# A change to a kernel

A Trainium2 kernel in Tile for eight cores. Each change is traced through the code before it is run; then its result is given, and at the end why.

## The inputs

From the reference program:

~~~python
kernel_name = 'mk_decoder_postln_d1_seqx_r8_4e7def'
~~~

The reference program's inputs, by name, type and shape, before any split over the cores:

~~~text
x: bfloat16 [128, 64, 128]
ctx_1024: bfloat16 [128, 64, 128]
L0_attn_Wq: bfloat16 [128, 128]
L0_attn_bq: bfloat16 [128]
L0_attn_Wk: bfloat16 [128, 128]
L0_attn_bk: bfloat16 [128]
L0_attn_Wv: bfloat16 [128, 128]
L0_attn_bv: bfloat16 [128]
L0_attn_Wg: bfloat16 [128, 128]
L0_attn_bg: bfloat16 [128]
L0_attn_Wo: bfloat16 [128, 128]
L0_attn_bo: bfloat16 [128]
L0_attn_gamma: bfloat16 [128]
L0_attn_beta: bfloat16 [128]
L0_xattn_wq_w: bfloat16 [128, 128]
L0_xattn_wq_b: bfloat16 [128]
L0_xattn_wk_w: bfloat16 [128, 128]
L0_xattn_wk_b: bfloat16 [128]
L0_xattn_wv_w: bfloat16 [128, 128]
L0_xattn_wv_b: bfloat16 [128]
L0_xattn_wo_w: bfloat16 [128, 128]
L0_xattn_wo_b: bfloat16 [128]
L0_ffn_w_qkv: bfloat16 [128, 384]
L0_ffn_w_o: bfloat16 [128, 128]
L0_ffn_g1: bfloat16 [128]
L0_ffn_b1: bfloat16 [128]
L0_ffn_wg: bfloat16 [128, 8]
L0_ffn_w1: bfloat16 [8, 128, 512]
L0_ffn_bb1: bfloat16 [8, 512]
L0_ffn_w2: bfloat16 [8, 512, 128]
L0_ffn_bb2: bfloat16 [8, 128]
L0_ffn_g2: bfloat16 [128]
L0_ffn_b2: bfloat16 [128]
~~~

## The kernel

This version passes the check below.

~~~python
import math
import ml_dtypes
import numpy as np
from concourse import mybir
BF = mybir.dt.bfloat16
F32 = mybir.dt.float32
ACTF = mybir.ActivationFunctionType
ALU = mybir.AluOpType
AX = mybir.AxisListType
NT = 1024
RS8 = 1.0 / math.sqrt(8.0)
NS = 4
W = NT // NS
NB = 16 // NS
NTI = 8 // NS
NG = 4 // NS
OFFS = [0, 5, 10, 15]
LNEXP = "natural_log_exp_and_others"
GELU = "gelu_apprx_tanh_and_others"
def input_shard_spec():
    ax = ("core_a", "core_b", "hbm")
    return {"x": (ax, None, None), "ctx_1024": (ax, None, None)}
def tables():
    p = np.arange(128)
    q = np.arange(64)
    ident = np.eye(128)
    cen = np.eye(128) - 1.0 / 128
    ones = np.full((128, 128), 1.0 / 128)
    one1 = np.ones((128, 64))
    cmask = (q[None, :] >= (p % 64)[:, None]).astype(np.float64)
    cb = np.concatenate([ident, cen, ones, one1, cmask], axis=1).astype(ml_dtypes.bfloat16)
    maskj = ((p[:, None] % 32) // 8 == np.arange(4)[None, :]).astype(np.float64)
    d = q[None, :] - (p % 64)[:, None]
    ret = np.where(d >= 0, np.power(0.99, np.maximum(d, 0)) * RS8, 0.0)
    eps = np.full((128, 1), 1e-5)
    cf = np.concatenate([maskj, ret, eps], axis=1).astype(np.float32)
    return cb, cf
def kernel(tc, ins, outs):
    nc = tc.nc
    cb_np, cf_np = tables()
    cb_d = nc.inline_tensor(cb_np, name="cb_tab")
    cf_d = nc.inline_tensor(cf_np, name="cf_tab")
    V, S, T, G, SP = nc.vector, nc.scalar, nc.tensor, nc.gpsimd, nc.sync
    with (
        tc.sbuf_pool(name="const", bufs=1) as cp,
        tc.sbuf_pool(name="act", bufs=1) as ap_,
        tc.sbuf_pool(name="work", bufs=2) as wp,
    ):
        def after(inst, earlier):
            for e in earlier:
                tc.add_manual_dep(inst, e.name, mybir.DependencyInfo(mybir.DependencyClass.NoSync, mybir.DependencyReason.DATA), reason="order")
        acts = []
        def table(name):
            i = S.preload_act_table_set(name)
            after(getattr(i, "ins", i), acts)
            acts.clear()
            return getattr(i, "ins", i)
        def actq(**kw):
            i = S.activation(**kw)
            acts.append(getattr(i, "ins", i))
            return acts[-1]
        S.preload_act_table_set("sigmoid_and_others")
        xin = ap_.tile([128, 8, 128], BF, name="xin")
        cin = ap_.tile([128, 8, 128], BF, name="cin")
        cb = cp.tile([128, cb_np.shape[1]], BF, name="cb")
        cf = cp.tile([128, cf_np.shape[1]], F32, name="cf")
        xv = ins["x"].rearrange("b s d -> (b s) d").rearrange("(t p) d -> p t d", p=128)
        cv = ins["ctx_1024"].rearrange("b s d -> (b s) d").rearrange("(t p) d -> p t d", p=128)
        def wload(eng, key, shape=None, src=None, name=None):
            a = ins[key]
            t = cp.tile(shape or list(a.shape), BF, name=name or key)
            eng.dma_start(out=t[:], in_=src if src is not None else a[:, :])
            return t
        vec1 = ["L0_attn_bv", "L0_attn_bg", "L0_attn_bk", "L0_attn_bq", "L0_attn_gamma", "L0_attn_beta", "L0_attn_bo"]
        vec2 = ["L0_xattn_wq_b", "L0_xattn_wk_b", "L0_xattn_wv_b", "L0_xattn_wo_b", "L0_ffn_g1", "L0_ffn_b1"]
        rows1 = cp.tile([32, 128], BF, name="rows1")
        rows2 = cp.tile([32, 128], BF, name="rows2")
        SP.dma_start(out=xin[:, 0:4, :], in_=xv[:, 0:4, :])
        S.dma_start(out=cb[:], in_=cb_d[:, :])
        SP.dma_start(out=xin[:, 4:8, :], in_=xv[:, 4:8, :])
        wk = wload(S, "L0_attn_Wk")
        wq = wload(SP, "L0_attn_Wq")
        S.dma_start(out=cf[:], in_=cf_d[:, :])
        wv = wload(SP, "L0_attn_Wv")
        wg = wload(S, "L0_attn_Wg")
        for i, v in enumerate(vec1):
            G.dma_start(out=rows1[i:i + 1, :], in_=ins[v].rearrange("(o d) -> o d", o=1))
        x_wk = wload(SP, "L0_xattn_wk_w")
        x_wv = wload(SP, "L0_xattn_wv_w")
        SP.dma_start(out=cin[:], in_=cv)
        wo = wload(SP, "L0_attn_Wo")
        x_wq = wload(SP, "L0_xattn_wq_w")
        x_wo = wload(SP, "L0_xattn_wo_w")
        for i, v in enumerate(vec2):
            G.dma_start(out=rows2[i:i + 1, :], in_=ins[v].rearrange("(o d) -> o d", o=1))
        f_qkv = wload(SP, "L0_ffn_w_qkv")
        f_wo = wload(SP, "L0_ffn_w_o")
        f_wg = wload(SP, "L0_ffn_wg")
        f_bb2 = wload(SP, "L0_ffn_bb2")
        f_bb1 = wload(SP, "L0_ffn_bb1")
        w1 = wload(SP, "L0_ffn_w1", [128, 8, 512], ins["L0_ffn_w1"].rearrange("e d f -> d e f"))
        w2 = wload(SP, "L0_ffn_w2", [128, 8, 4, 128], ins["L0_ffn_w2"].rearrange("e (p c) d -> p e c d", c=4))
        g2b = cp.tile([128, 128], BF, name="g2b")
        b2b = cp.tile([128, 128], BF, name="b2b")
        for t, k in ((g2b, "L0_ffn_g2"), (b2b, "L0_ffn_b2")):
            SP.dma_start(out=t[:], in_=ins[k][:].partition_broadcast(128))
        ID = cb[:, 0:128]
        CEN = cb[:, 128:256]
        ONE = cb[:, 256:384]
        ONE1 = cb[0:1, 384:448]
        MSK = cb[:, 448:512]
        MJ = [cf[:, j:j + 1] for j in range(4)]
        RET = cf[:, 4:68]
        EPS = cf[:, 68:69]
        vx1 = ap_.tile([128, 16, 8, 32], BF, name="vx1")
        vx2 = ap_.tile([128, 16, 8, 18], BF, name="vx2")
        vx3 = ap_.tile([128, 16, 8, 18], BF, name="vx3")
        V.memset(vx1[:], 0.0)
        for v in (vx2, vx3):
            V.memset(v[:], 0.0)
            for h2 in range(2):
                G.memset(v[64 * h2:64 * h2 + 64, :, :, 9 * h2 + 8:9 * h2 + 9], 1.0)
        mhalf = cp.tile([128, 8], F32, name="mhalf")
        V.memset(mhalf[:], -0.5)
        psum = tc.psum_pool(name="psA", bufs=3)
        pp = psum.__enter__()
        def mi(n=512, dt=F32):
            return pp.tile([128, n], dt, name="mi", tag="mi", bufs=3)
        def zct():
            return pp.tile([128, W], F32, name="zc", tag="zc", bufs=2)
        def sc():
            return pp.tile([128, 512], F32, name="sc", tag="sc", bufs=3)
        def big(name):
            return ap_.tile([128, NT], BF, name=name)
        xT, cT, qT, kT, k2T, oT, x1T, x2T, gT, nT, hT = [
            big(n) for n in ("xT", "cT", "qT", "kT", "k2T", "oT", "x1T", "x2T", "gT", "nT", "hT")]
        qm = ap_.tile([128, 4, NT], BF, name="qm")
        pT = ap_.tile([128, 8, NT], BF, name="pT")
        osb = ap_.tile([128, 8, 128], BF, name="osb")
        rall = ap_.tile([128, 8, 32], F32, name="rall")
        cols1 = cp.tile([128, 32], F32, name="cols1")
        cols2 = cp.tile([128, 32], F32, name="cols2")
        colsb = cp.tile([128, 2, 32], BF, name="colsb")
        bb1c = cp.tile([128, 4, 8], F32, name="bb1c")
        cbias = cp.tile([128, 2], F32, name="cbias")
        woc = cp.tile([128, 128], BF, name="woc")
        fwoc = cp.tile([128, 128], BF, name="fwoc")
        xw = {n: cp.tile([128, 128], BF, name="xw" + n) for n in "qkvo"}
        def col(v):
            if v in vec1:
                i = vec1.index(v)
                return cols1[:, i:i + 1]
            i = vec2.index(v)
            return cols2[:, i:i + 1]
        def colb(v):
            if v in vec1:
                i = vec1.index(v)
                return colsb[:, 0, i:i + 1]
            i = vec2.index(v)
            return colsb[:, 1, i:i + 1]
        def hs(st):
            return slice(st * W, st * W + W)
        def h5(hf):
            return slice(hf * 512, hf * 512 + 512)
        def transpose_in(src, dst, st, ev):
            pt = mi(1024, BF)
            for t in range(NTI):
                T.transpose(pt[:, t * 128:(t + 1) * 128], src[:, st * NTI + t, :], ID)
            ev(dst[:, hs(st)], pt[:, 0:W])
        def vcopy(o, i):
            V.tensor_copy(out=o, in_=i)
        def scopy(o, i):
            S.activation(out=o, in_=i, func=ACTF.Copy)
        def proj(lhsT, rhsT, st):
            pt = mi()
            T.matmul(pt[:, 0:W], lhsT=lhsT, rhs=rhsT[:, hs(st)], start=True, stop=True)
            return pt[:, 0:W]
        def vadd(dst, pt, st, bias):
            if bias is None:
                V.tensor_copy(out=dst[:, hs(st)], in_=pt)
            else:
                V.tensor_scalar(out=dst[:, hs(st)], in0=pt, scalar1=bias, scalar2=None, op0=ALU.add)
        def qmask(st):
            for j in range(4):
                V.tensor_scalar(out=qm[:, j, hs(st)], in0=qT[:, hs(st)], scalar1=MJ[j], scalar2=None, op0=ALU.mult)
        def vproj(srcT, wvt, st, brow=None):
            pt = mi()
            pv = pt[:, 0:W].rearrange("p (b x) -> p b x", b=NB)
            wr = wvt.rearrange("p (a h e) -> p a h e", h=2, e=8)
            if brow is not None:
                br = brow.rearrange("p (a h e) -> p a h e", h=2, e=8)
                for h2 in range(2):
                    T.matmul(pv[64 * h2:64 * h2 + 64].rearrange("p b (a e) -> p b a e", e=8), lhsT=ONE1,
                             rhs=br[:, :, h2, :].unsqueeze(1).to_broadcast([1, NB, 8, 8]),
                             start=True, stop=False, tile_position=(0, 64 * h2))
            for h2 in range(2):
                for bi in range(NB):
                    b = st * NB + bi
                    T.matmul(pv[64 * h2:64 * h2 + 64, bi, :], lhsT=srcT[:, b * 64:b * 64 + 64],
                             rhs=wr[:, :, h2, :], start=brow is None, stop=brow is None or bi == NB - 1, tile_position=(0, 64 * h2))
            return pt[:, 0:W]
        def vevac(pt, vx, st, w, engs):
            pv = pt.rearrange("p (b a e) -> p b a e", b=NB, a=8)
            for h2 in range(2):
                r = slice(64 * h2, 64 * h2 + 64)
                engs[h2](vx[r, st * NB:st * NB + NB, :, h2 * w:h2 * w + 8], pv[r])
        def scores(kT_, g4, g):
            pt = sc()
            r = slice(32 * g, 32 * g + 32)
            pv = pt[:].rearrange("p (jj b q) -> p jj b q", jj=2, b=4)
            for bi in range(4):
                b = g4 * 4 + bi
                cs = slice(b * 64, b * 64 + 64)
                for h2 in range(2):
                    T.matmul(pv[64 * h2:64 * h2 + 64, :, bi, :], lhsT=kT_[r, cs], rhs=qm[r, h2::2, cs],
                             start=True, stop=True, tile_position=(32 * g, 64 * h2))
            return pt
        def pdst(g4, g):
            return pT[:, 2 * g:2 * g + 2, g4 * 256:(g4 + 1) * 256]
        def ln_tail(zc, bias, dst, st):
            sq = wp.tile([128, W], BF, name=f"sq{st}")
            if bias is None:
                S.activation(out=sq[:], in_=zc[:], func=ACTF.Square)
            else:
                S.activation(out=sq[:], in_=zc[:], func=ACTF.Square, bias=bias)
            yield
            pv = mi()
            T.matmul(pv[:, 0:W], lhsT=ONE, rhs=sq[:], start=True, stop=True)
            lnv = wp.tile([128, W], F32, name=f"lnv{st}")
            S.activation(out=lnv[:], in_=pv[:, 0:W], func=ACTF.Ln, bias=EPS)
            yield
            rs = wp.tile([128, W], F32, name=f"rs{st}")
            S.activation(out=rs[:], in_=lnv[:], func=ACTF.Exp, scale=-0.5)
            yield
            if bias is None:
                V.tensor_tensor(out=dst[:, hs(st)], in0=zc[:], in1=rs[:], op=ALU.mult)
            else:
                V.scalar_tensor_tensor(out=dst[:, hs(st)], in0=zc[:], scalar=bias, in1=rs[:], op0=ALU.add, op1=ALU.mult)
            yield
        def prep1():
            pr = mi(1024, BF)
            T.transpose(pr[:, 0:len(vec1)], rows1[0:len(vec1), :], ID[0:len(vec1), 0:len(vec1)])
            V.tensor_copy(out=cols1[:, 0:len(vec1)], in_=pr[:, 0:len(vec1)])
            V.tensor_copy(out=colsb[:, 0, 0:len(vec1)], in_=pr[:, 0:len(vec1)])
        def prep_k():
            for nm, src in (("k", x_wk), ("v", x_wv)):
                pt = mi()
                T.matmul(pt[:, 0:128], lhsT=src[:], rhs=ID, start=True, stop=True)
                S.activation(out=xw[nm][:], in_=pt[:, 0:128], func=ACTF.Copy)
            pr = mi(1024, BF)
            T.transpose(pr[:, 0:len(vec2)], rows2[0:len(vec2), :], ID[0:len(vec2), 0:len(vec2)])
            V.tensor_copy(out=cols2[:, 0:len(vec2)], in_=pr[:, 0:len(vec2)])
            V.tensor_copy(out=colsb[:, 1, 0:len(vec2)], in_=pr[:, 0:len(vec2)])
        def center(src, dst):
            sm = cp.tile([128, 1], F32, name="sm", tag="sm", bufs=2)
            V.tensor_reduce(out=sm[:], in_=src[:], axis=AX.X, op=ALU.add)
            V.tensor_scalar(out=sm[:], in0=sm[:], scalar1=1.0 / 128, scalar2=None, op0=ALU.mult)
            V.tensor_scalar(out=dst[:], in0=src[:], scalar1=sm[:], scalar2=None, op0=ALU.subtract)
        def prep_o():
            center(wo, woc)
            pt = mi()
            T.matmul(pt[:, 0:1], lhsT=CEN, rhs=colb("L0_attn_bo"), start=True, stop=True)
            V.tensor_copy(out=cbias[:, 0:1], in_=pt[:, 0:1])
        def prep_q():
            pt = mi()
            T.matmul(pt[:, 0:128], lhsT=x_wq[:], rhs=ID, start=True, stop=True)
            S.activation(out=xw["q"][:], in_=pt[:, 0:128], func=ACTF.Copy)
            pt = mi()
            T.matmul(pt[:, 0:128], lhsT=x_wo[:], rhs=CEN, start=True, stop=True)
            S.activation(out=xw["o"][:], in_=pt[:, 0:128], func=ACTF.Copy)
            pt = mi()
            T.matmul(pt[:, 0:1], lhsT=CEN, rhs=colb("L0_xattn_wo_b"), start=True, stop=False)
            T.matmul(pt[:, 0:1], lhsT=xw["o"][:], rhs=colb("L0_xattn_wv_b"), start=False, stop=True)
            V.tensor_copy(out=cbias[:, 1:2], in_=pt[:, 0:1])
        def prep_f():
            center(f_wo, fwoc)
            pr = mi(1024, BF)
            for c in range(4):
                T.transpose(pr[:, c * 8:c * 8 + 8], f_bb1[0:8, c::4], ID[0:8, 0:8])
            V.tensor_copy(out=bb1c[:], in_=pr[:, 0:32].rearrange("p (c e) -> p c e", c=4))
        def stage_gate(st):
            pt = proj(wg[:], xT, st)
            actq(out=gT[:, hs(st)], in_=pt, func=ACTF.Sigmoid, bias=col("L0_attn_bg"))
        def ctx_kv(st):
            transpose_in(cin, cT, st, vcopy)
            pt = proj(xw["k"][:], cT, st)
            vadd(k2T, pt, st, col("L0_xattn_wk_b"))
            yield
            vevac(vproj(cT, xw["v"][:], st), vx2, st, 9, (scopy, vcopy))
            yield
        def softmax_pv(vx, st, rbase):
            for tp in range(NTI // 2):
                po = mi()
                pov = po[:, 0:288].rearrange("p (t a w) -> p t a w", t=2, a=8)
                for ti in range(2):
                    t = st * NTI + tp * 2 + ti
                    for bb in range(2):
                        b = 2 * t + bb
                        for pr_ in range(8):
                            T.matmul(pov[64 * bb:64 * bb + 64, ti, pr_, :], lhsT=pT[:, pr_, b * 64:b * 64 + 64],
                                     rhs=vx[:, b, pr_, :], start=True, stop=True, tile_position=(0, 64 * bb))
                pw = po[:, 0:288].rearrange("p (x w) -> p x w", w=9)
                t0 = st * NTI + tp * 2
                r = rall[:, rbase + t0 // 2, :]
                V.reciprocal(out=r, in_=pw[:, :, 8])
                V.tensor_tensor(out=osb[:, t0:t0 + 2, :].rearrange("p t (h e) -> p (t h) e", e=8),
                                in0=pw[:, :, 0:8], in1=r.unsqueeze(2).to_broadcast([128, 32, 8]), op=ALU.mult)
                yield
            pt = mi(1024, BF)
            for ti in range(NTI):
                T.transpose(pt[:, ti * 128:(ti + 1) * 128], osb[:, st * NTI + ti, :], ID)
            V.tensor_copy(out=oT[:, hs(st)], in_=pt[:, 0:W])
            yield
        def attn_softmax(kT_, vx, st, rbase, causal):
            for g4 in range(st * NG, st * NG + NG):
                for g in range(4):
                    pt = scores(kT_, g4, g)
                    S.activation(out=pdst(g4, g), in_=pt[:].rearrange("p (x n) -> p x n", x=2), func=ACTF.Exp, scale=RS8)
                    if causal:
                        o = pdst(g4, g).rearrange("p x (b q) -> p x b q", q=64)
                        V.tensor_tensor(out=o, in0=o, in1=MSK.unsqueeze(1).unsqueeze(1).to_broadcast([128, 2, 4, 64]), op=ALU.mult)
                    yield
            yield from softmax_pv(vx, st, rbase)
        def stream(st):
            vadd(kT, proj(wk[:], xT, st), st, col("L0_attn_bk"))
            vadd(qT, proj(wq[:], xT, st), st, col("L0_attn_bq"))
            yield
            qmask(st)
            vevac(vproj(xT, wv[:], st, rows1[0:1, :]), vx1, st, 8, (scopy, scopy))
            yield
            for g4 in range(st * NG, st * NG + NG):
                for g in range(4):
                    pt = scores(kT, g4, g)
                    o = pdst(g4, g).rearrange("p x (b q) -> p x b q", q=64)
                    mk = RET.unsqueeze(1).unsqueeze(1).to_broadcast([128, 2, 4, 64])
                    if g == 1:
                        tmp = wp.tile([128, 512], BF, name=f"sraw{st}")
                        S.activation(out=tmp[:], in_=pt[:], func=ACTF.Copy)
                        G.tensor_tensor(out=o, in0=tmp[:].rearrange("p (x b q) -> p x b q", x=2, b=4), in1=mk, op=ALU.mult)
                    else:
                        V.tensor_tensor(out=o, in0=pt[:].rearrange("p (x b q) -> p x b q", x=2, b=4), in1=mk, op=ALU.mult)
                    yield
            po = mi()
            vf = vx1[:].rearrange("p b (a r) w -> p b a (r w)", r=2)
            for bi in range(NB):
                b = st * NB + bi
                for par in range(2):
                    for a in range(4):
                        T.matmul(po[32 * a:32 * a + 32, bi * 64:bi * 64 + 64], lhsT=vf[:, b, a, 16 * par:16 * par + 32],
                                 rhs=pT[:, 2 * a + par, b * 64:b * 64 + 64], start=(par == 0), stop=(par == 1),
                                 tile_position=(0, 32 * a))
            S.activation(out=oT[:, hs(st)], in_=po[:, 0:W], func=ACTF.Copy)
            yield
            zc = zct()
            T.matmul(zc[:], lhsT=CEN, rhs=oT[:, hs(st)], start=True, stop=True)
            yield from ln_tail(zc, None, nT, st)
            V.tensor_scalar(out=nT[:, hs(st)], in0=nT[:, hs(st)], scalar1=col("L0_attn_gamma"), scalar2=col("L0_attn_beta"),
                            op0=ALU.mult, op1=ALU.add)
            V.tensor_tensor(out=nT[:, hs(st)], in0=nT[:, hs(st)], in1=gT[:, hs(st)], op=ALU.mult)
            zc = zct()
            T.matmul(zc[:], lhsT=CEN, rhs=xT[:, hs(st)], start=True, stop=False)
            T.matmul(zc[:], lhsT=woc[:], rhs=nT[:, hs(st)], start=False, stop=True)
            yield
            yield from ln_tail(zc, cbias[:, 0:1], x1T, st)
            vadd(qT, proj(xw["q"][:], x1T, st), st, col("L0_xattn_wq_b"))
            qmask(st)
            yield
            yield from attn_softmax(k2T, vx2, st, 0, False)
            zc = zct()
            T.matmul(zc[:], lhsT=CEN, rhs=x1T[:, hs(st)], start=True, stop=False)
            T.matmul(zc[:], lhsT=xw["o"][:], rhs=oT[:, hs(st)], start=False, stop=True)
            yield
            yield from ln_tail(zc, cbias[:, 1:2], x2T, st)
            vadd(kT, proj(f_qkv[:, 128:256], x2T, st), st, None)
            vadd(qT, proj(f_qkv[:, 0:128], x2T, st), st, None)
            yield
            qmask(st)
            vevac(vproj(x2T, f_qkv[:, 256:384], st), vx3, st, 9, (scopy, vcopy))
            yield
            yield from attn_softmax(kT, vx3, st, 4, True)
            zc = zct()
            T.matmul(zc[:], lhsT=CEN, rhs=x2T[:, hs(st)], start=True, stop=False)
            T.matmul(zc[:], lhsT=fwoc[:], rhs=oT[:, hs(st)], start=False, stop=True)
            yield
            yield from ln_tail(zc, None, nT, st)
            V.tensor_scalar(out=hT[:, hs(st)], in0=nT[:, hs(st)], scalar1=col("L0_ffn_g1"), scalar2=col("L0_ffn_b1"),
                            op0=ALU.mult, op1=ALU.add)
            yield
        wr_ = ap_.tile([128, 8, 8], F32, name="wr")
        wT = ap_.tile([8, 8, 128], BF, name="wT")
        def tcols(st, t):
            return slice(st * 512 + t, st * 512 + 512, 4)
        def router(st):
            pl = mi()
            plv = pl[:, 0:32].rearrange("p (t e) -> p t e", e=8)
            for t in range(4):
                T.matmul(plv[:, t, :], lhsT=hT[:, tcols(st, t)], rhs=f_wg[:], start=True, stop=True)
            lg = wp.tile([128, 4, 8], F32, name="lg")
            ex = wp.tile([128, 4, 8], F32, name="ex")
            mk = wp.tile([128, 4, 8], F32, name="mk")
            s8 = wp.tile([128, 4, 8], F32, name="s8")
            wrb = wp.tile([128, 4, 8], BF, name="wrb")
            sm = wp.tile([128, 4], F32, name="smr")
            bc = [128, 4, 8]
            V.tensor_copy(out=lg[:], in_=plv)
            for t in range(4):
                V.max(out=s8[:, t, :], in_=lg[:, t, :])
            V.tensor_tensor(out=mk[:], in0=lg[:], in1=s8[:, :, 1:2].to_broadcast(bc), op=ALU.is_ge)
            V.tensor_tensor(out=lg[:], in0=lg[:], in1=s8[:, :, 0:1].to_broadcast(bc), op=ALU.subtract)
            actq(out=ex[:], in_=lg[:], func=ACTF.Exp)
            yield
            V.tensor_tensor(out=ex[:], in0=ex[:], in1=mk[:], op=ALU.mult)
            V.tensor_reduce(out=sm[:], in_=ex[:], axis=AX.X, op=ALU.add)
            V.reciprocal(out=sm[:], in_=sm[:])
            w = wr_[:, st * 4:st * 4 + 4, :]
            V.tensor_tensor(out=w, in0=ex[:], in1=sm[:].unsqueeze(2).to_broadcast(bc), op=ALU.mult)
            V.tensor_copy(out=wrb[:], in_=w)
            pw8 = mi(1024, BF)
            for t in range(4):
                T.transpose(pw8[0:8, t * 128:(t + 1) * 128], wrb[:, t, :], ID)
            V.tensor_copy(out=wT[:, st * 4:st * 4 + 4, :], in_=pw8[0:8, 0:512].rearrange("p (t n) -> p t n", t=4))
            yield
        prep1()
        for st in range(NS):
            transpose_in(xin, xT, st, vcopy if st % 2 == 0 else scopy)
        for st in range(NS):
            stage_gate(st)
        table(LNEXP)
        def side():
            for _ in range(2 if NS == 4 else 6):
                yield
            prep_k()
            yield
            prep_o()
            yield
            yield from ctx_kv(0)
            prep_q()
            yield
            for st in range(1, NS):
                yield from ctx_kv(st)
            prep_f()
            yield
        done = set()
        def run(st):
            yield from stream(st)
            done.add(st)
            hf = st // (NS // 2)
            if all(i in done for i in range(hf * (NS // 2), (hf + 1) * (NS // 2))):
                yield from router(hf)
        gens = [(run(st), OFFS[st]) for st in range(NS)] + [(side(), 0)]
        step = 0
        live = list(gens)
        while live:
            for item in list(live):
                if step >= item[1] and next(item[0], "end") == "end":
                    live.remove(item)
            step += 1
        psum.__exit__(None, None, None)
        acc = ap_.tile([128, 8, 128], F32, name="acc")
        xb = ap_.tile([128, 8, 128], BF, name="xb")
        fin = ap_.tile([128, 8, 128], BF, name="fin")
        u = ap_.tile([128, 8, 128], F32, name="u")
        every = [ap_.tile([128, 8, 512], BF, name=f"every{i}") for i in range(2)]
        ov = outs[0].rearrange("b s d -> (b s) d").rearrange("(r h p t) d -> h p r (t d)", r=8, h=2, p=128)
        with (
            tc.psum_pool(name="psM", bufs=2, reuse_waits="tile") as pm,
            tc.psum_pool(name="psY", bufs=3, reuse_waits="tile") as py_,
            tc.psum_pool(name="psX", bufs=1, reuse_waits="tile") as px,
        ):
            tg = table(GELU)
            def base(st):
                pb = px.tile([128, 512], F32, name="pb", tag="px")
                for ti in range(4):
                    o = pb[:, ti * 128:(ti + 1) * 128]
                    T.matmul(o, lhsT=hT[:, tcols(st, ti)], rhs=ID, start=True, stop=False)
                    T.matmul(o, lhsT=wT[:, st * 4 + ti, :], rhs=f_bb2[:], start=False, stop=True)
                V.tensor_copy(out=acc[:, st * 4:st * 4 + 4, :], in_=pb[:].rearrange("p (t d) -> p t d", t=4))
            def xbase(st):
                pt = px.tile([128, 1024], BF, name="ptx", tag="px")
                for t in range(4):
                    T.transpose(pt[:, t * 128:(t + 1) * 128], x2T[:, tcols(st, t)], ID)
                V.tensor_tensor(out=xb[:, st * 4:st * 4 + 4, :], in0=pt[:, 0:512].rearrange("p (t d) -> p t d", t=4),
                                in1=b2b[:].unsqueeze(1).to_broadcast([128, 4, 128]), op=ALU.add)
            def mm1(e, c, st, h1):
                pt = pm.tile([128, 1024], F32, name="pm", tag="pm")
                halves = (0, 1) if st is None else (st,)
                for hf in halves:
                    T.matmul(pt[:, h5(hf)], lhsT=w1[:, e, c::4], rhs=hT[:, h5(hf)], start=True, stop=True)
                sl = slice(0, 1024) if st is None else h5(st)
                actq(out=h1[:, c, sl], in_=pt[:, sl], func=ACTF.Gelu_apprx_tanh, bias=bb1c[:, c, e:e + 1])
                if e == 0:
                    after(acts[-1], [tg])
            def mm2(e, t8, h1, pyt, k):
                st, t = t8 // 4, t8 % 4
                o = pyt[:, k * 128:(k + 1) * 128]
                for c in range(4):
                    T.matmul(o, lhsT=h1[:, c, tcols(st, t)], rhs=w2[:, e, c, :], start=(c == 0), stop=(c == 3))
            def comb(e, t8, pyt, k):
                V.scalar_tensor_tensor(out=acc[:, t8, :], in0=pyt[:, k * 128:(k + 1) * 128], scalar=wr_[:, t8, e:e + 1],
                                       in1=acc[:, t8, :], op0=ALU.mult, op1=ALU.add)
            def pytile():
                return py_.tile([128, 512], F32, name="py", tag="py")
            st6 = ap_.tile([128, 8, 6], F32, name="st6")
            mv = ap_.tile([128, 2, 8, 2], F32, name="mv")
            rs = ap_.tile([128, 2, 8], F32, name="rs2")
            def stats(src, i, tl):
                for t in tl:
                    V.bn_stats(out=st6[:, t, :], in_=src[:, t, :])
                for t in tl:
                    V.bn_aggr(out=mv[:, i, t, :], in_=st6[:, t, :])
            def rstd(i, tl, act):
                sl = slice(tl[0], tl[-1] + 1)
                if act:
                    after(actq(out=rs[:, i, sl], in_=mv[:, i, sl, 1], func=ACTF.Ln, bias=EPS), [tl_])
                    S.activation(out=rs[:, i, sl], in_=rs[:, i, sl], func=ACTF.Exp, scale=-0.5)
                else:
                    G.tensor_scalar(out=rs[:, i, sl], in0=mv[:, i, sl, 1], scalar1=1e-5, scalar2=None, op0=ALU.add)
                    G.tensor_tensor(out=rs[:, i, sl], in0=rs[:, i, sl], in1=mhalf[:, sl], op=ALU.pow)
            def final(tl, act):
                stats(acc, 0, tl)
                rstd(0, tl, act)
                for t in tl:
                    V.scalar_tensor_tensor(out=u[:, t, :], in0=acc[:, t, :], scalar=mv[:, 0, t, 0:1], in1=g2b[:],
                                           op0=ALU.subtract, op1=ALU.mult)
                yield
                for t in tl:
                    V.scalar_tensor_tensor(out=u[:, t, :], in0=u[:, t, :], scalar=rs[:, 0, t:t + 1], in1=xb[:, t, :],
                                           op0=ALU.mult, op1=ALU.add)
                stats(u, 1, tl)
                rstd(1, tl, act)
                yield
                for t in tl:
                    V.tensor_scalar(out=fin[:, t, :], in0=u[:, t, :], scalar1=mv[:, 1, t, 0:1], scalar2=rs[:, 1, t:t + 1],
                                    op0=ALU.subtract, op1=ALU.mult)
                yield
            def send(st):
                with tc.collective(replica_groups=[list(range(8))], shared_outs=[every[st][:]], sems=1) as cc:
                    (recv,) = cc.sems
                    cc.remote_dma_broadcast_einops(every[st][:], fin[:, st * 4:st * 4 + 4, :].rearrange("p t d -> p (t d)"),
                                                   remote_sem=recv, repeat="R p f -> S p R f")
                    cc.wait_inc(recv, 16, acquire=[every[st][:]])
                for i in range(2):
                    (SP, S)[i].dma_start(out=ov[st, :, i * 4:i * 4 + 4], in_=every[st][:, i * 4:i * 4 + 4, :])
            units = [(e, None) for e in range(6)] + [(6, 0), (7, 0), (6, 1), (7, 1)]
            prev = None
            def second(prev, c):
                if prev is None:
                    return
                e, st, h1 = prev
                if st is None:
                    if c % 2 == 0:
                        prev_py[0] = pytile()
                    for k in range(2):
                        t8 = c * 2 + k
                        kk = (c % 2) * 2 + k
                        mm2(e, t8, h1, prev_py[0], kk)
                        comb(e, t8, prev_py[0], kk)
                else:
                    if c == 0:
                        prev_py[0] = pytile()
                    mm2(e, st * 4 + c, h1, prev_py[0], c)
                    comb(e, st * 4 + c, prev_py[0], c)
            prev_py = [None]
            h1s = {}
            pend = None
            base(0)
            base(1)
            fA = None
            for ui, (e, st) in enumerate(units):
                h1 = wp.tile([128, 4, 1024], BF, name="h1", tag="h1", bufs=3)
                for c in range(4):
                    mm1(e, c, st, h1)
                    second(prev, c)
                    if fA is not None:
                        if next(fA, "done") == "done":
                            fA = None
                            send(0)
                prev = (e, st, h1)
                if ui == 1:
                    xbase(0)
                    xbase(1)
                if ui == 8:
                    fA = final([0, 1, 2, 3], False)
            tl_ = table(LNEXP)
            for c in range(4):
                second(prev, c)
                if fA is not None and next(fA, "done") == "done":
                    fA = None
                    send(0)
            for _ in final([4, 5, 6, 7], True):
                pass
            send(1)
~~~

## The check

Each version is built for the chip and then run in the instruction-level simulator with its race detector on. The run must end, and the outputs must be finite and agree with the reference within bounds. A version can fail by a data race, a semaphore race, a deadlock, NaN or inf, wrong values, a read of memory that it has not written, or a refusal by the build. The simulator fills memory that was never written with NaN and refuses most reads of bytes that still belong to an earlier tile. Tile gives a tile its slot at its first write; tiles of one tag take their slots in the order in which the code first writes them, while other ready work may be reordered; a deadlock over slots is found when the kernel is built.

## Change 1, to the kernel above

~~~diff
--- before.py
+++ after.py
@@ -9,6 +9,8 @@
 AX = mybir.AxisListType
 NT = 1024
 RS8 = 1.0 / math.sqrt(8.0)
+ET_ = mybir.EngineType
+MANUAL = {ET_.PE, ET_.Activation, ET_.DVE}
 NS = 4
 W = NT // NS
 NB = 16 // NS
@@ -126,8 +128,9 @@
         pp = psum.__enter__()
         def mi(n=512, dt=F32):
             return pp.tile([128, n], dt, name="mi", tag="mi", bufs=3)
-        def zct():
-            return pp.tile([128, W], F32, name="zc", tag="zc", bufs=2)
+        zcall = pp.tile([128, NT], F32, name="zcall", tag="zcall", bufs=1)
+        def zct(st):
+            return zcall[:, st * W:(st + 1) * W]
         def sc():
             return pp.tile([128, 512], F32, name="sc", tag="sc", bufs=3)
         def big(name):
@@ -220,9 +223,9 @@
         def ln_tail(zc, bias, dst, st):
             sq = wp.tile([128, W], BF, name=f"sq{st}")
             if bias is None:
-                S.activation(out=sq[:], in_=zc[:], func=ACTF.Square)
+                S.activation(out=sq[:], in_=zc, func=ACTF.Square)
             else:
-                S.activation(out=sq[:], in_=zc[:], func=ACTF.Square, bias=bias)
+                S.activation(out=sq[:], in_=zc, func=ACTF.Square, bias=bias)
             yield
             pv = mi()
             T.matmul(pv[:, 0:W], lhsT=ONE, rhs=sq[:], start=True, stop=True)
@@ -233,9 +236,9 @@
             S.activation(out=rs[:], in_=lnv[:], func=ACTF.Exp, scale=-0.5)
             yield
             if bias is None:
-                V.tensor_tensor(out=dst[:, hs(st)], in0=zc[:], in1=rs[:], op=ALU.mult)
+                V.tensor_tensor(out=dst[:, hs(st)], in0=zc, in1=rs[:], op=ALU.mult)
             else:
-                V.scalar_tensor_tensor(out=dst[:, hs(st)], in0=zc[:], scalar=bias, in1=rs[:], op0=ALU.add, op1=ALU.mult)
+                V.scalar_tensor_tensor(out=dst[:, hs(st)], in0=zc, scalar=bias, in1=rs[:], op0=ALU.add, op1=ALU.mult)
             yield
         def prep1():
             pr = mi(1024, BF)
@@ -351,24 +354,24 @@
                                  tile_position=(0, 32 * a))
             S.activation(out=oT[:, hs(st)], in_=po[:, 0:W], func=ACTF.Copy)
             yield
-            zc = zct()
-            T.matmul(zc[:], lhsT=CEN, rhs=oT[:, hs(st)], start=True, stop=True)
+            zc = zct(st)
+            T.matmul(zc, lhsT=CEN, rhs=oT[:, hs(st)], start=True, stop=True)
             yield from ln_tail(zc, None, nT, st)
             V.tensor_scalar(out=nT[:, hs(st)], in0=nT[:, hs(st)], scalar1=col("L0_attn_gamma"), scalar2=col("L0_attn_beta"),
                             op0=ALU.mult, op1=ALU.add)
             V.tensor_tensor(out=nT[:, hs(st)], in0=nT[:, hs(st)], in1=gT[:, hs(st)], op=ALU.mult)
-            zc = zct()
-            T.matmul(zc[:], lhsT=CEN, rhs=xT[:, hs(st)], start=True, stop=False)
-            T.matmul(zc[:], lhsT=woc[:], rhs=nT[:, hs(st)], start=False, stop=True)
+            zc = zct(st)
+            T.matmul(zc, lhsT=CEN, rhs=xT[:, hs(st)], start=True, stop=False)
+            T.matmul(zc, lhsT=woc[:], rhs=nT[:, hs(st)], start=False, stop=True)
             yield
             yield from ln_tail(zc, cbias[:, 0:1], x1T, st)
             vadd(qT, proj(xw["q"][:], x1T, st), st, col("L0_xattn_wq_b"))
             qmask(st)
             yield
             yield from attn_softmax(k2T, vx2, st, 0, False)
-            zc = zct()
-            T.matmul(zc[:], lhsT=CEN, rhs=x1T[:, hs(st)], start=True, stop=False)
-            T.matmul(zc[:], lhsT=xw["o"][:], rhs=oT[:, hs(st)], start=False, stop=True)
+            zc = zct(st)
+            T.matmul(zc, lhsT=CEN, rhs=x1T[:, hs(st)], start=True, stop=False)
+            T.matmul(zc, lhsT=xw["o"][:], rhs=oT[:, hs(st)], start=False, stop=True)
             yield
             yield from ln_tail(zc, cbias[:, 1:2], x2T, st)
             vadd(kT, proj(f_qkv[:, 128:256], x2T, st), st, None)
@@ -378,9 +381,9 @@
             vevac(vproj(x2T, f_qkv[:, 256:384], st), vx3, st, 9, (scopy, vcopy))
             yield
             yield from attn_softmax(kT, vx3, st, 4, True)
-            zc = zct()
-            T.matmul(zc[:], lhsT=CEN, rhs=x2T[:, hs(st)], start=True, stop=False)
-            T.matmul(zc[:], lhsT=fwoc[:], rhs=oT[:, hs(st)], start=False, stop=True)
+            zc = zct(st)
+            T.matmul(zc, lhsT=CEN, rhs=x2T[:, hs(st)], start=True, stop=False)
+            T.matmul(zc, lhsT=fwoc[:], rhs=oT[:, hs(st)], start=False, stop=True)
             yield
             yield from ln_tail(zc, None, nT, st)
             V.tensor_scalar(out=hT[:, hs(st)], in0=nT[:, hs(st)], scalar1=col("L0_ffn_g1"), scalar2=col("L0_ffn_b1"),
@@ -450,11 +453,12 @@
         gens = [(run(st), OFFS[st]) for st in range(NS)] + [(side(), 0)]
         step = 0
         live = list(gens)
-        while live:
-            for item in list(live):
-                if step >= item[1] and next(item[0], "end") == "end":
-                    live.remove(item)
-            step += 1
+        with tc.manual_schedule(engines=MANUAL):
+            while live:
+                for item in list(live):
+                    if step >= item[1] and next(item[0], "end") == "end":
+                        live.remove(item)
+                step += 1
         psum.__exit__(None, None, None)
         acc = ap_.tile([128, 8, 128], F32, name="acc")
         xb = ap_.tile([128, 8, 128], BF, name="xb")
~~~

### Trace

1. The diff, hunk by hunk.
 - Constants: `ET_` and `MANUAL = {PE, Activation, DVE}`. No buffer.
 - `zcall`: one PSUM tile [128, 1024] F32, tag `zcall`, bufs=1. It replaces tag `zc` (bufs=2, [128, 256] F32). `zct(st)` now returns columns `st*256:(st+1)*256`.
 - `ln_tail`, two hunks: `zc[:]` becomes `zc` in the Square and in the final multiply.
 - `stream`, two hunks: four `zct()` calls become `zct(st)`, and the matmul outputs become `zc`.
 - Driver loop: the `while live` loop is wrapped in `tc.manual_schedule(engines=MANUAL)`.

2. Space in psA. Before: `mi` 3 × 2048, `sc` 3 × 2048 and `zc` 2 tiles padded to 2048 each, which is 6144 + 6144 + 4096 = 16384 bytes. After: `zcall` takes 1024 × 4 = 4096 bytes with bufs=1, so the sum is 6144 + 6144 + 4096 = 16384 bytes. PSUM has 16 KiB per partition, so the pool fits exactly, as before. The later pools take 2×4096 + 3×2048 + 2048 = 16384 bytes and open after `psum.__exit__`; they are unchanged.

3. Bank placement of the slices. Stream 0 has bytes 0–1023 and stream 1 has 1024–2047, both in the first bank. Stream 2 has 2048–3071 and stream 3 has 3072–4095, in the second. Each matmul writes 256 fp32 columns, so none crosses a bank. The tile starts on a bank because PSUM tiles are padded to banks. The operands are F32 slices: PE writes them, ACT and DVE read them, and GpSimd does not touch them. The DVE multiply has one PSUM tensor input (`zc`) with `rs` in SBUF, which is legal under the Trainium skill's PSUM page.

4. Names. `zct` has four callers, and each passes `st`, which is `stream`'s argument. `ln_tail` receives an access pattern and uses it without `[:]` in all four places. No `zc[:]` remains and no caller of the zero-argument form remains. Each read slice was written whole (256 columns, 128 partitions) by a preceding matmul of the same stream, so no unwritten bytes are read.

5. Does sharing a bank break an accumulation? The PSUM page of the Trainium skill states that a `first_mm` matmul clears the bits of the whole 2 KiB bank on the quadrants written, so a start by stream 1 between the two halves of stream 0's group would turn an add into an overwrite. The groups are pairs such as
 `T.matmul(zc, lhsT=CEN, rhs=xT[:, hs(st)], start=True, stop=False)`
 `T.matmul(zc, lhsT=woc[:], rhs=nT[:, hs(st)], start=False, stop=True)`
 No `yield` stands between them, in any of the three pairs, and the fourth zc matmul is a single start-and-stop. The driver runs one generator to its next yield, so nothing of another stream is traced between them. PE is in `MANUAL`, so its order is the traced order. Even where the second matmul waits for `nT`, the PE queue waits with it, and matmuls complete in program order.

6. What of a clear that comes later, while stream 0's finished sum is still being read? The sum lives from its matmul through Square, Ln, Exp and the final multiply, about four yields. Stream 1's start within that span clears bits only; the data of columns 0–255 stay, and nothing accumulates onto them again before the next start. The values survive.

7. Bank collision. Stream 1's PE write to columns 256–511 can be traced near stream 0's ACT Square or DVE multiply on columns 0–255, in the same bank and quadrants. The ACT Square of one stream can also meet the DVE multiply of the other. Before, these were separate tiles in separate banks. All four slices now belong to one tensor, and the scheduler serializes any same-bank pair of two engines within a tensor, whether or not the columns overlap. Two PE writes here use full 128-row operands, not different row tiles, so queue order is enough. Ordered.

8. Reuse of a slice by its own stream. Stream 0's second zc matmul overwrites columns 0–255 after the first `ln_tail`'s multiply. It is the same tensor and an overlapping range, so the write-after-read edge is tracked. Formerly slot release did this.

9. Can fixed order on three engines deadlock over slots? In traced order a hold occurs only if a tile's first write precedes the last access of the tile whose slot it needs.
 - `sc`: written by `scores` and evacuated by ACT or DVE before the yield; one live at a time in traced order, with 3 slots.
 - `mi`: `proj`+`vadd`, `vproj`+`vevac`, `pv`+Ln, `po`+evacuation, the transposes, each `prep_*` and the router's `pl`/`pw8` all write and evacuate before the next yield. In `prep_q` each `pt` is read before the next is made.
 - `zcall`: one tile with one allocation, so no slot wait. With four streams offset by 5 and zc lifetimes spanning yields, two rotating slots could have met a third live tile here; fixed slices remove that case.
 - `wp`: `sq`, `lnv`, `rs` and `sraw` are named per stream, and a stream's uses run one after another. The `lg` family has two uses in all with bufs=2.
 Thus the traced order itself is a valid sequential run.

10. Cross-stream edges from step 7. They run from earlier traced access to later traced access, the same direction as the three fixed queues. Pool keeps its free order: `G.tensor_tensor` for g == 1 reads `tmp` from ACT and feeds PE's retention matmul, both traced consistently. First trip: at step 0 stream 0 and side start. At step 2 side enters `prep_k`, which needs `rows2` by DMA from a queue with no dependency on PE. Middle, step 5: stream 1 starts. Last: stream 3 starts at 15, and the routers run after pairs 0,1 and 2,3. No backward edge appears.

11. Table order. `table(LNEXP)` stands before the block. The router's `actq` Exp stays in `acts`, so the later GELU preload is still placed after it. Semaphores are generated, and none is written by hand in the change. The internals of `manual_schedule` are not printed; only the fixed order is relied on.

12. Weighing. No certain fault was found. The riskiest new access is stream 1's `start=True` matmul in the bank that holds stream 0's live sum. It is closed by the adjacent matmul pairs in PE order and by the same-bank serialization within the one tensor `zcall`. The remaining doubt lies in the unseen scheduling block. The forecast is a pass.

Verdict before the run: it passes the check (chance of passing: 82 in 100).

### Result

The version passed the check.

## Why change 1 passed

A near version deadlocked:

~~~text
concourse.bass_interp.DeadlockException: Deadlock detected!
Tile zc_922 (needed by I-923, InstMatmult from kernel.py::372) is waiting for a slot of tag 'zc' (without tag= or offset=, a tile's tag is its name) of pool 'psA' (bufs=2); all of that tag's slots are held by zc_865, zc_918.
If the tiles on a line above must be live at the same time, raise bufs= for their tag or give some of them another tag.
Core 0, ins I-924, InstMatmult from kernel.py::373 deadlocked waiting for instruction I-923, InstMatmult from kernel.py::372 to start in instruction I-924
[cut]
~~~

From that version to this one (the hunks that bear on the fault; 3 others are left out):

~~~diff
--- before.py
+++ after.py
@@ -129,6 +129,7 @@
         def mi(n=512, dt=F32):
             return pp.tile([128, n], dt, name="mi", tag="mi", bufs=3)
-        def zct():
-            return pp.tile([128, W], F32, name="zc", tag="zc", bufs=2)
+        zcall = pp.tile([128, NT], F32, name="zcall", tag="zcall", bufs=1)
+        def zct(st):
+            return zcall[:, st * W:(st + 1) * W]
         def sc():
             return pp.tile([128, 512], F32, name="sc", tag="sc", bufs=3)
@@ -354,13 +355,13 @@
             S.activation(out=oT[:, hs(st)], in_=po[:, 0:W], func=ACTF.Copy)
             yield
-            zc = zct()
-            T.matmul(zc[:], lhsT=CEN, rhs=oT[:, hs(st)], start=True, stop=True)
+            zc = zct(st)
+            T.matmul(zc, lhsT=CEN, rhs=oT[:, hs(st)], start=True, stop=True)
             yield from ln_tail(zc, None, nT, st)
             V.tensor_scalar(out=nT[:, hs(st)], in0=nT[:, hs(st)], scalar1=col("L0_attn_gamma"), scalar2=col("L0_attn_beta"),
                             op0=ALU.mult, op1=ALU.add)
             V.tensor_tensor(out=nT[:, hs(st)], in0=nT[:, hs(st)], in1=gT[:, hs(st)], op=ALU.mult)
-            zc = zct()
-            T.matmul(zc[:], lhsT=CEN, rhs=xT[:, hs(st)], start=True, stop=False)
-            T.matmul(zc[:], lhsT=woc[:], rhs=nT[:, hs(st)], start=False, stop=True)
+            zc = zct(st)
+            T.matmul(zc, lhsT=CEN, rhs=xT[:, hs(st)], start=True, stop=False)
+            T.matmul(zc, lhsT=woc[:], rhs=nT[:, hs(st)], start=False, stop=True)
             yield
             yield from ln_tail(zc, cbias[:, 0:1], x1T, st)
@@ -369,7 +370,7 @@
             yield
             yield from attn_softmax(k2T, vx2, st, 0, False)
-            zc = zct()
-            T.matmul(zc[:], lhsT=CEN, rhs=x1T[:, hs(st)], start=True, stop=False)
-            T.matmul(zc[:], lhsT=xw["o"][:], rhs=oT[:, hs(st)], start=False, stop=True)
+            zc = zct(st)
+            T.matmul(zc, lhsT=CEN, rhs=x1T[:, hs(st)], start=True, stop=False)
+            T.matmul(zc, lhsT=xw["o"][:], rhs=oT[:, hs(st)], start=False, stop=True)
             yield
             yield from ln_tail(zc, cbias[:, 1:2], x2T, st)
~~~

The place to break was the slot supply of `zc` under an order fixed on PE, Activation and DVE. The rule comes from the message: a first write waits until a slot of its tag is free. In the near version two slots served four streams.

Counting yields, a stream holds a zc tile over local steps 7–10, 11–15, 23–27 and 36–40; offsets are 0, 5, 10, 15. At global step 23 stream 0 writes its third zc, while stream 2's second (21–25) and stream 3's first (22–25) are still live. These are zc_922, zc_865 and zc_918: lines 372 and 373 in the message are, counted from the hunk that starts at the near version's line 369, the pair whose second matmul has `lhsT=xw["o"][:]`, and by this count no other zc write meets two live tiles.

To free a slot, DVE must multiply `zc` by `rs`, which needs the `ONE` matmul of those streams' `ln_tail`. That matmul is traced later in step 23, so it queues on PE behind I-923: a cycle.

`return zcall[:, st * W:(st + 1) * W]` gives each stream its own columns of one tile, so no zc write waits for a slot. Bank sharing holds because no yield splits an accumulating pair. In the passing kernel without the fixed order, the scheduler could place that matmul ahead.

The trace in hindsight. Step 9 decided it: fixed slices remove the case in which two rotating slots meet a third live tile. The near run confirms that case, which the trace put as "could have met"; the recount places it at step 23. Steps 5 and 9 take the order on PE to be the traced order and, with steps 11 and 12, rest on the unprinted inside of `manual_schedule`; the near deadlock agrees with an in-order PE. The pass settles the doubt about the slots, and about bank sharing in the simulator only; a chip run is not run.

To carry over. When a manual schedule fixes engine order over interleaved generators, count, step by step, the live tiles of each tag whose life spans yields. When tiles are merged into one bank, also check that no accumulating group there is split by another group's start.
